# A change to a kernel

A Trainium2 kernel in Tile for eight cores. Each change is traced through the code before it is run; then its result is given, and at the end why.

## The inputs

From the reference program:

~~~python
kernel_name = 'mk_sandwich_d1_jaxref_r8_a65bbf'
~~~

The reference program's inputs, by name, type and shape, before any split over the cores:

~~~text
L0_attn_x: bfloat16 [4, 512, 256]
L0_attn_Wq: bfloat16 [256, 256]
L0_attn_Wk: bfloat16 [256, 256]
L0_attn_Wv: bfloat16 [256, 256]
L0_attn_Wo: bfloat16 [256, 256]
L0_ffn_gate_w: bfloat16 [16, 256]
L0_ffn_expert_gate_up: bfloat16 [16, 352, 256]
L0_ffn_expert_down: bfloat16 [16, 256, 176]
L0_ffn_shared_gate_up: bfloat16 [1408, 256]
L0_ffn_shared_down: bfloat16 [256, 704]
L0_ffn_shared_gate_vec: bfloat16 [1, 256]
~~~

## The kernel

This version passes the check below.

~~~python
import numpy as np
from concourse import mybir
import concourse.bass as bass
F16 = mybir.dt.float16
BF = mybir.dt.bfloat16
F32 = mybir.dt.float32
I32 = mybir.dt.int32
ACT = mybir.ActivationFunctionType
ALU = mybir.AluOpType
EPS = 1e-5
G8 = [list(range(8))]
NT = 28
def input_shard_spec():
    return {
        "L0_attn_x": (("core_a", "core_b"), None, None),
        "L0_ffn_expert_gate_up": (("core_a", "core_b", "hbm"), None, None),
        "L0_ffn_expert_down": (("core_a", "core_b", "hbm"), None, None),
    }
def _constants():
    ident = np.eye(128, dtype=np.float32)
    perm = np.zeros((128, 256), np.float32)
    for hd in range(8):
        for d in range(16):
            perm[16 * hd + d, 32 * hd + d] = 1.0
            if d % 2 == 0:
                perm[16 * hd + d + 1, 32 * hd + 16 + d] = -1.0
            else:
                perm[16 * hd + d - 1, 32 * hd + 16 + d] = 1.0
    r = np.arange(128)
    fold = ((r[:, None] // 32 == r[None, :] // 32) & (r[:, None] % 16 == r[None, :] % 16)).astype(np.float32)
    p88 = np.zeros((128, 88), np.float32)
    for e in range(2):
        for gu in range(2):
            for t in range(22):
                p88[44 * e + 22 * gu + t, 44 * (t // 11) + 22 * e + 11 * gu + t % 11] = 1.0
    c1 = np.concatenate([perm, ident], 1)
    c2 = np.concatenate([fold, p88], 1)
    inv = 10000.0 ** (-np.arange(0, 16, 2, dtype=np.float32) / 16.0)
    ang = np.arange(512, dtype=np.float32)[:, None] * inv[None, :].astype(np.float32)
    cos, sin = np.cos(ang), np.sin(ang)
    tab = np.zeros((128, 512), np.float32)
    for p in range(128):
        d = p % 32
        tab[p] = cos[:, d // 2] if d < 16 else sin[:, (d - 16) // 2]
    by_half = []
    for h in range(2):
        m = (np.arange(128)[:, None] <= 2 * np.arange(64)[None, :] + h).astype(np.float32)
        by_half.append(np.concatenate([tab[:, h::2], m], 1))
    f = np.float16
    return c1.astype(f), c2.astype(f), tab.astype(f), np.stack(by_half).astype(f)
def kernel(tc, ins, outs):
    nc = tc.nc
    ET = mybir.EngineType
    with tc.manual_schedule(engines={ET.PE, ET.Activation, ET.DVE}):
        _body(tc, nc, ins, outs)
def _body(tc, nc, ins, outs):
    c1_np, c2_np, tab_np, hq_np = _constants()
    c1_d = nc.inline_tensor(c1_np, name="c1")
    c2_d = nc.inline_tensor(c2_np, name="c2")
    tab_d = nc.inline_tensor(tab_np, name="rope")
    hq_d = nc.inline_tensor(hq_np, name="rope_half")
    x_d = ins["L0_attn_x"]
    out_d = outs[0]
    with tc.sbuf_pool(name="sb", bufs=1) as sb, tc.sbuf_pool(name="wk", bufs=3) as wk, \
            tc.psum_pool(name="ps", bufs=1) as ps:
        def big(name):
            return ps.tile([128, 2, 512], F32, name=name, tag="big", bufs=3)
        def one(name, tag="one"):
            return ps.tile([128, 512], F32, name=name, tag=tag, bufs=1)
        nc.scalar.preload_act_table_set("natural_log_exp_and_others")
        xt = [sb.tile([128, 2, 256], BF, name="xt%d" % t) for t in range(2)]
        c1 = sb.tile([128, 384], F16, name="c1")
        c2 = sb.tile([128, 216], F16, name="c2")
        tab = sb.tile([128, 512], F16, name="tab")
        wn = {nm: sb.tile([128, 2, 256], BF, name="w" + nm) for nm in ("k", "q", "v", "o")}
        def load_x(t):
            nc.sync.dma_start(out=xt[t][:], in_=x_d[0, 256 * t:256 * t + 256, :].rearrange("(j p) d -> p j d", p=128))
        def load_w(nm, eng):
            eng.dma_start(out=wn[nm][:], in_=ins["L0_attn_W" + nm].rearrange("(b p) i -> p b i", p=128))
        load_x(0)
        nc.scalar.dma_start(out=c1[:], in_=c1_d[:, :])
        load_x(1)
        load_w("q", nc.scalar)
        load_w("k", nc.scalar)
        nc.scalar.dma_start(out=tab[:], in_=tab_d[:, :])
        load_w("v", nc.scalar)
        warm = sb.tile([128, 512], BF, name="warm")
        nc.vector.memset(warm[:], 0.0)
        pid = nc.sync.partition_id()
        h = nc.sync.snap(pid % 2)
        hq = sb.tile([128, 320], F16, name="hq")
        nc.sync.dma_start(out=hq[:], in_=hq_d[bass.ds(h, 1)].rearrange("o p c -> (o p) c"))
        dve_h = nc.vector.snap(nc.vector.partition_id() % 2)
        VA = [sb.tile([128, 2, 16, 17], F16, name="VA%d" % t) for t in range(2)]
        eps = sb.tile([128, 1], F32, name="eps")
        nc.gpsimd.memset(eps[:], EPS)
        nc.gpsimd.dma_start(out=c2[:], in_=c2_d[:, :])
        for t in range(2):
            nc.gpsimd.memset(VA[t][:, :, :, 16:17], 1.0)
        gnat = sb.tile([88, 8, 256], BF, name="gnat")
        nc.sync.dma_start(out=gnat[:], in_=ins["L0_ffn_expert_gate_up"].rearrange("e (q j) h -> (e q) j h", j=8))
        snat = sb.tile([88, 2, 256], BF, name="snat")
        nc.sync.dma_start(out=snat[:], in_=ins["L0_ffn_shared_gate_up"].rearrange("(g c q) h -> c q g h", g=2, c=8)[bass.ds(pid, 1)].rearrange("o q g h -> (o q) g h"))
        dnat = sb.tile([128, 2, 2, 176], BF, name="dnat")
        for e in range(2):
            nc.gpsimd.dma_start(out=dnat[:, :, e, :], in_=ins["L0_ffn_expert_down"][e].rearrange("(hh p) i -> p hh i", p=128))
        sdnat = sb.tile([128, 2, 96], BF, name="sdnat")
        nc.gpsimd.memset(sdnat[:, :, 88:96], 0.0)
        nc.sync.dma_start(out=sdnat[:, :, 0:88], in_=ins["L0_ffn_shared_down"].rearrange("(hh p) (c q) -> c p hh q", p=128, c=8)[bass.ds(pid, 1)].rearrange("o p hh q -> (o p) hh q"))
        load_w("o", nc.sync)
        xq = sb.tile([128, 2, 256], BF, name="xq")
        nc.sync.dma_start(out=xq[:], in_=x_d[0].rearrange("(t p g) d -> g p t d", g=2, p=128)[bass.ds(h, 1)].rearrange("o p t d -> (o p) t d"))
        gw = sb.tile([17, 256], BF, name="gw")
        nc.sync.dma_start(out=gw[0:16, :], in_=ins["L0_ffn_gate_w"][:, :])
        nc.sync.dma_start(out=gw[16:17, :], in_=ins["L0_ffn_shared_gate_vec"][:, :])
        GS = sb.tile([128, 16, 4, 6], BF, name="GS")
        GA = [sb.tile([128, 16, 4, 11], BF, name="GA%d" % i) for i in range(2)]
        D = [sb.tile([128, 256], BF, name="D%d" % i) for i in range(4)]
        nc.gpsimd.memset(GS[:, 8:16, :, 5], 0.0)
        dre = sb.tile([128, 2, 22, 2, 8], BF, name="dre")
        perm = c1[:, 0:256]
        ident = c1[:, 256:384]
        fold = c2[:, 0:128]
        p88 = c2[0:88, 128:216]
        mask = hq[:, 256:320]
        def rsqrt_act(var, n, name):
            lv = wk.tile([128, n], F32, name="lv_" + name)
            nc.scalar.activation(out=lv[:], in_=var, func=ACT.Ln, bias=eps[:, 0:1])
            y = wk.tile([128, n], F32, name="rs_" + name)
            nc.scalar.activation(out=y[:], in_=lv[:], func=ACT.Exp, scale=-0.5)
            return y
        def rsqrt_dve(var, name):
            v = wk.tile([128, 1], F32, name="v_" + name)
            nc.vector.tensor_scalar(out=v[:], in0=var, scalar1=EPS, scalar2=256.0, op0=ALU.add, op1=ALU.mult)
            y = wk.tile([128, 1], F32, name="y_" + name)
            nc.vector.tensor_scalar(out=y[:].bitcast(I32), in0=v[:].bitcast(I32), scalar1=-0.5, scalar2=1597463007.0, op0=ALU.mult, op1=ALU.add)
            for c in (3.0, 12.0):
                a = wk.tile([128, 1], F32, name="a_" + name)
                nc.vector.scalar_tensor_tensor(out=a[:], in0=y[:], scalar=v[:, 0:1], in1=y[:], op0=ALU.mult, op1=ALU.mult)
                y2 = wk.tile([128, 1], F32, name="y2_" + name)
                nc.vector.scalar_tensor_tensor(out=y2[:], in0=a[:], scalar=c, in1=y[:], op0=ALU.subtract, op1=ALU.mult)
                y = y2
            return y
        def stats(src, mv, name):
            bs = wk.tile([128, 6], F32, name="bs_" + name)
            nc.vector.bn_stats(out=bs[:], in_=src)
            nc.vector.bn_aggr(out=mv, in_=bs[:])
        xn = [sb.tile([128, 2, 256], F16, name="xn%d" % t) for t in range(2)]
        xnT = [sb.tile([128, 2, 256], F16, name="xnT%d" % t) for t in range(2)]
        wT = {nm: sb.tile([128, 2, 512], BF, name="wT" + nm) for nm in ("k", "q")}
        wvT = sb.tile([128, 2, 256], BF, name="wvT")
        KT = [sb.tile([128, 4, 256], F16, name="KT%d" % t) for t in range(2)]
        QT = [sb.tile([128, 4, 128], F16, name="QT%d" % t) for t in range(2)]
        mv1 = [sb.tile([128, 2, 2], F32, name="mv1_%d" % t) for t in range(2)]
        rs1 = {}
        def ln1_stats(t):
            bss = []
            for j in range(2):
                bs = wk.tile([128, 6], F32, name="bs_x", tag="bs_x", bufs=4)
                nc.vector.bn_stats(out=bs[:], in_=xt[t][:, j, :])
                bss.append(bs)
            for j, bs in enumerate(bss):
                nc.vector.bn_aggr(out=mv1[t][:, j, :], in_=bs[:])
            rs1[t] = rsqrt_act(mv1[t][:, :, 1], 2, "x%d" % t)
        def ln1_apply(t):
            eng = nc.vector if t == 0 else nc.gpsimd
            for j in range(2):
                eng.tensor_scalar(out=xn[t][:, j, :], in0=xt[t][:, j, :], scalar1=mv1[t][:, j, 0:1], scalar2=rs1[t][:, j:j + 1],
                                        op0=ALU.subtract, op1=ALU.mult)
        def x_transpose(t):
            xp = one("xp")
            xpv = xp[:].bitcast(F16)[:, 0:512].rearrange("p (a b) -> p a b", a=2)
            for jj in range(2):
                for hh in range(2):
                    nc.tensor.transpose(xpv[:, hh, 128 * jj:128 * jj + 128], xn[t][:, jj, 128 * hh:128 * hh + 128], ident)
            nc.vector.tensor_copy(xnT[t][:], xpv)
        def w_prep(nm):
            wp = big("wp")
            for ih in range(2):
                for b in range(2):
                    nc.tensor.matmul(wp[:, ih, 256 * b:256 * b + 256], lhsT=wn[nm][:, b, 128 * ih:128 * ih + 128], rhs=perm, start=True, stop=True)
            nc.scalar.copy(wT[nm][:, 0, :], wp[:, 0, :])
            if nm == "q":
                nc.vector.tensor_copy(wT[nm][:, 1, :], wp[:, 1, :])
            else:
                nc.scalar.copy(wT[nm][:, 1, :], wp[:, 1, :])
        def wv_prep():
            wvp = one("wvp", "two")
            wvv = wvp[:].bitcast(F16)
            for b in range(2):
                for ih in range(2):
                    nc.tensor.transpose(wvv[:, 256 * ih + 128 * b:256 * ih + 128 * b + 128], wn["v"][:, b, 128 * ih:128 * ih + 128].bitcast(F16), ident)
            nc.scalar.copy(wvT[:], wvp[:].bitcast(BF)[:, 0:512].rearrange("p (a b) -> p a b", a=2))
        def q_proj(t):
            qp = big("qp")
            for g in range(4):
                for ih in range(2):
                    nc.tensor.matmul(qp[:, g // 2, 256 * (g % 2):256 * (g % 2) + 256], lhsT=wT["q"][:, ih, 128 * g:128 * g + 128],
                                     rhs=xnT[t][:, ih, :], start=(ih == 0), stop=(ih == 1))
            QA = wk.tile([128, 4, 128], F16, name="QA")
            src = qp[:].rearrange("p b (a c g) -> p g (b a) c", a=2, g=2)[:, bass.ds(dve_h, 1)].rearrange("p o a c -> p (o a) c")
            nc.vector.tensor_tensor(out=QA[:], in0=src, in1=hq[:, 128 * t:128 * t + 128].unsqueeze(1).to_broadcast([128, 4, 128]), op=ALU.mult)
            return QA
        def q_fold(t, QA):
            qs = one("qs", "two")
            nc.tensor.matmul(qs[:], lhsT=fold, rhs=QA[:].rearrange("p a b -> p (a b)"), start=True, stop=True)
            nc.scalar.mul(QT[t][:].rearrange("p a b -> p (a b)"), qs[:], 0.25)
        def k_proj(t):
            kp = big("kp")
            for g in range(4):
                for ih in range(2):
                    nc.tensor.matmul(kp[:, g // 2, 256 * (g % 2):256 * (g % 2) + 256], lhsT=wT["k"][:, ih, 128 * g:128 * g + 128],
                                     rhs=xnT[t][:, ih, :], start=(ih == 0), stop=(ih == 1))
            for g in (1, 3):
                nc.vector.tensor_tensor(out=KT[t][:, g - 1:g + 1, :], in0=kp[:, g // 2, :].rearrange("p (a c) -> p a c", a=2),
                                        in1=tab[:, 256 * t:256 * t + 256].unsqueeze(1).to_broadcast([128, 2, 256]), op=ALU.mult)
        def v_proj(t):
            vp = big("vp")[:, 0, :]
            for j in range(2):
                for ih in range(2):
                    nc.tensor.matmul(vp[:, 256 * j:256 * j + 256], lhsT=xnT[t][:, ih, 128 * j:128 * j + 128], rhs=wvT[:, ih, :], start=(ih == 0), stop=(ih == 1))
            nc.scalar.copy(VA[t][:, :, :, 0:16], vp.rearrange("p (j h d) -> p j h d", j=2, d=16))
        def prep_gate_up(hh):
            gp = big("gp")
            gv = gp[:].bitcast(F16)
            for j in range(8):
                nc.tensor.transpose(gv[:, 0, 88 * j:88 * j + 88], gnat[:, j, 128 * hh:128 * hh + 128].bitcast(F16), p88)
            for gu in range(2):
                nc.tensor.transpose(gv[:, 1, 88 * gu:88 * gu + 88], snat[:, gu, 128 * hh:128 * hh + 128].bitcast(F16), ident[0:88, 0:88])
            gb = gp[:].bitcast(BF)
            ssrc = gb[:, 1, 0:176].rearrange("p (g q) -> p g q", g=2)
            nc.vector.tensor_copy(GS[:, :, 2 * hh:2 * hh + 2, 0:5], ssrc[:, :, 0:80].rearrange("p g (m q) -> p q g m", m=5))
            nc.vector.tensor_copy(GS[:, 0:8, 2 * hh:2 * hh + 2, 5], ssrc[:, :, 80:88].rearrange("p g q -> p q g"))
            src = gb[:, 0, 0:704].rearrange("p (j r e c) -> p r e j c", j=8, r=2, e=2)
            for grp in range(2):
                dst = GA[grp][:, :, 2 * hh:2 * hh + 2, :].rearrange("p (e j) g t -> p e j (g t)", e=2)
                nc.vector.tensor_copy(dst, src[:, grp])
        def prep_down():
            for hh in range(2):
                nc.gpsimd.tensor_copy(dre[:, hh], dnat[:, hh].rearrange("p e (t j) -> p t e j", j=8))
            dp = big("dp")
            dv = dp[:].bitcast(F16)
            db = dp[:].bitcast(BF)
            for hh in range(2):
                nc.tensor.transpose(dv[0:96, 1, 128 * hh:128 * hh + 128], sdnat[:, hh, :].bitcast(F16), ident)
            for gr in range(3):
                n = (128, 128, 96)[gr]
                for hh in range(2):
                    src = dre[:, hh].rearrange("p t e j -> p (t e j)")[:, 128 * gr:128 * gr + n].bitcast(F16)
                    nc.tensor.transpose(dv[0:n, 0, 256 * gr + 128 * hh:256 * gr + 128 * hh + 128], src, ident)
            nc.vector.tensor_copy(D[3][0:96, :], db[0:96, 1, 0:256])
            for gr in range(3):
                n = (128, 128, 96)[gr]
                nc.vector.tensor_copy(D[gr][0:n, :], db[0:n, 0, 256 * gr:256 * gr + 256])
        GSall = sb.tile([128, 8 * 16, 4, 6], BF, name="GSall")
        GAall = [sb.tile([128, 8 * 16, 4, 11], BF, name="GAall%d" % i) for i in range(2)]
        DS = sb.tile([128, 6, 256], BF, name="DS")
        DA = sb.tile([128, 8, 256], BF, name="DA")
        DB = sb.tile([128, 8, 256], BF, name="DB")
        DC = sb.tile([128, 6, 256], BF, name="DC")
        def send_weights():
            gpat = "R p c -> S p R c"
            dpat = "R (t p) f -> S (R p) t f"
            def gop(dst, src):
                return (dst[:].rearrange("p (r q) a t -> p r (q a t)", r=8), src[:].rearrange("p q a t -> p (q a t)"), gpat, dst)
            sends = [gop(GSall, GS), (DS[:], D[3][0:96, :], dpat, DS), gop(GAall[0], GA[0]), (DA[:], D[0][:], dpat, DA),
                     gop(GAall[1], GA[1]), (DB[:], D[1][:], dpat, DB), (DC[:], D[2][0:96, :], dpat, DC)]
            with tc.collective(replica_groups=G8, shared_outs=[s[3][:] for s in sends], sems=7) as cc:
                incs = [cc.remote_dma_broadcast_einops(d, s, remote_sem=cc.sems[i], repeat=pat, sizes={"p": 16} if pat is dpat else None) for i, (d, s, pat, _) in enumerate(sends)]
                for i, s in enumerate(sends):
                    cc.wait_inc(cc.sems[i], incs[i], acquire=[s[3][:]])
        def w_gu(t, k, hh):
            if t >= 22:
                return GSall[:, :, 2 * hh + k, t - 22]
            return GAall[t // 11][:, :, 2 * hh + k, t % 11]
        def w_d(t):
            if t >= 22:
                return DS[:, t - 22, :]
            return (DA, DB, DC)[t // 8][:, t % 8, :]
        WoT = sb.tile([128, 2, 256], BF, name="WoT")
        gwT = sb.tile([128, 2, 17], BF, name="gwT")
        def wo_prep():
            op_ = one("op_", "two")
            ov = op_[:].bitcast(F16)
            for b in range(2):
                for hh in range(2):
                    nc.tensor.transpose(ov[:, 256 * hh + 128 * b:256 * hh + 128 * b + 128], wn["o"][:, b, 128 * hh:128 * hh + 128].bitcast(F16), ident)
            for hh in range(2):
                nc.tensor.transpose(ov[:, 512 + 32 * hh:512 + 32 * hh + 17], gw[:, 128 * hh:128 * hh + 128].bitcast(F16), ident[0:17, 0:17])
            ob_ = op_[:].bitcast(BF)
            nc.vector.tensor_copy(WoT[:], ob_[:, 0:512].rearrange("p (a b) -> p a b", a=2))
            nc.vector.tensor_copy(gwT[:], ob_[:, 512:576].rearrange("p (a b) -> p a b", a=2)[:, :, 0:17])
        NB = {0: (128, 64), 1: (128, 128, 128, 64)}
        W = {0: 192, 1: 448}
        def att_scores(t, g):
            res = []
            for pr in range(2):
                sx = big("sx")
                for kb in range(len(NB[t])):
                    n = NB[t][kb]
                    for i in range(2):
                        rows = slice(64 * pr + 32 * i, 64 * pr + 32 * i + 32)
                        nc.tensor.matmul(sx[:, i, 128 * kb:128 * kb + n], lhsT=KT[kb // 2][rows, g, 128 * (kb % 2):128 * (kb % 2) + 128], rhs=QT[t][rows, g, 128 - n:128],
                                         start=True, stop=True, tile_position=(64 * pr + 32 * i, 0))
                px = wk.tile([128, 2, W[t]], BF, name="px%d" % t, tag="px%d" % t, bufs=6)
                nc.scalar.activation(out=px[:], in_=sx[:, :, 0:W[t]], func=ACT.Exp)
                vx = px[:, :, W[t] - 192:W[t]].rearrange("p i (a c) -> p i a c", c=64)[:, :, 0:3:2, :]
                nc.vector.tensor_tensor(out=vx, in0=vx, in1=mask.unsqueeze(1).unsqueeze(1).to_broadcast([128, 2, 2, 64]), op=ALU.mult)
                res.append(px)
            return res
        def att_pv(t, g, pxs, po):
            nb = len(NB[t])
            for j in range(4):
                hd = 4 * g + j
                px, i = pxs[j // 2], j % 2
                for kb in range(nb):
                    n = NB[t][kb]
                    nc.tensor.matmul(po[128 - n:128, hd, 0:17], lhsT=px[:, i, 128 * kb:128 * kb + n], rhs=VA[kb // 2][:, kb % 2, hd, :],
                                     start=(kb == 0), stop=(kb == nb - 1), skip_group_check=True, tile_position=(0, 128 - n))
        x1 = [sb.tile([128, 256], F32, name="x1_%d" % t) for t in range(2)]
        x1c = [sb.tile([128, 256], F32, name="x1c_%d" % t) for t in range(2)]
        xn2T = [sb.tile([128, 2, 128], F16, name="xn2T%d" % t) for t in range(2)]
        cwsg = [sb.tile([128, 2, 128], BF, name="cwsg%d" % t) for t in range(2)]
        def rsqrt_steps(var, name, out):
            v = wk.tile([128, 1], F32, name="v_" + name)
            nc.vector.tensor_scalar(out=v[:], in0=var, scalar1=EPS, scalar2=256.0, op0=ALU.add, op1=ALU.mult)
            yield "D"
            y = wk.tile([128, 1], F32, name="y_" + name)
            nc.vector.tensor_scalar(out=y[:].bitcast(I32), in0=v[:].bitcast(I32), scalar1=-0.5, scalar2=1597463007.0, op0=ALU.mult, op1=ALU.add)
            yield "D"
            for c in (3.0, 12.0):
                a = wk.tile([128, 1], F32, name="a_" + name)
                nc.vector.scalar_tensor_tensor(out=a[:], in0=y[:], scalar=v[:, 0:1], in1=y[:], op0=ALU.mult, op1=ALU.mult)
                yield "D"
                y2 = wk.tile([128, 1], F32, name="y2_" + name)
                nc.vector.scalar_tensor_tensor(out=y2[:], in0=a[:], scalar=c, in1=y[:], op0=ALU.subtract, op1=ALU.mult)
                yield "D"
                y = y2
            out.append(y)
        def ln_steps(src, name, out):
            bs = wk.tile([128, 6], F32, name="bs_" + name)
            nc.vector.bn_stats(out=bs[:], in_=src)
            yield "D"
            mv = wk.tile([128, 2], F32, name="mv_" + name)
            nc.vector.bn_aggr(out=mv[:], in_=bs[:])
            yield "D"
            out.append(mv)
            yield from rsqrt_steps(mv[:, 1:2], name, out)
        def mid(t, po, use_exp):
            nm = "m%d" % t
            rc = wk.tile([128, 16], F32, name="rc")
            nc.vector.reciprocal(out=rc[:], in_=po[:, :, 16])
            yield "D"
            an = wk.tile([128, 256], F16, name="an")
            nc.vector.tensor_tensor(out=an[:].rearrange("p (h d) -> p h d", d=16), in0=po[:, :, 0:16], in1=rc[:].unsqueeze(2).to_broadcast([128, 16, 16]), op=ALU.mult)
            yield "D"
            tp = one("tp", "two")
            tv = tp[:].bitcast(F16)
            for kk in range(2):
                nc.tensor.transpose(tv[:, 128 * kk:128 * kk + 128], an[:, 128 * kk:128 * kk + 128], ident)
            yield "P"
            aT = wk.tile([128, 256], F16, name="aT")
            nc.vector.tensor_copy(aT[:], tv[:, 0:256])
            yield "D"
            wo = one("wo", "two")
            for kk in range(2):
                nc.tensor.matmul(wo[:, 0:256], lhsT=aT[:, 128 * kk:128 * kk + 128], rhs=WoT[:, kk, :], start=(kk == 0), stop=(kk == 1))
            yield "P"
            o1, o2 = [], []
            yield from ln_steps(wo[:, 0:256], "a" + nm, o1)
            mv, rs = o1
            nc.vector.scalar_tensor_tensor(out=x1[t][:], in0=wo[:, 0:256], scalar=rs[:, 0:1], in1=xq[:, t, :], op0=ALU.mult, op1=ALU.add)
            yield "D"
            yield from ln_steps(x1[t][:], "b" + nm, o2)
            mv2, rs2 = o2
            xn2 = wk.tile([128, 256], F16, name="xn2")
            nc.vector.tensor_scalar(out=xn2[:], in0=x1[t][:], scalar1=mv2[:, 0:1], scalar2=rs2[:, 0:1], op0=ALU.subtract, op1=ALU.mult)
            yield "D"
            tp = one("tp2", "two")
            tv = tp[:].bitcast(F16)
            for kk in range(2):
                nc.tensor.transpose(tv[:, 128 * kk:128 * kk + 128], xn2[:, 128 * kk:128 * kk + 128], ident)
            yield "P"
            nc.vector.tensor_copy(xn2T[t][:], tv[:, 0:256].rearrange("p (a b) -> p a b", a=2))
            yield "X"
            lg = one("lg", "two")
            for kk in range(2):
                nc.tensor.matmul(lg[:, 0:17], lhsT=xn2T[t][:, kk, :], rhs=gwT[:, kk, :], start=(kk == 0), stop=(kk == 1))
            yield "P"
            l = wk.tile([128, 17], F32, name="l")
            nc.vector.tensor_copy(l[:], lg[:, 0:17])
            yield "D"
            m8 = wk.tile([128, 8], F32, name="m8")
            nc.vector.max(out=m8[:], in_=l[:, 0:16])
            ls = wk.tile([128, 17], F32, name="ls")
            nc.vector.tensor_scalar(out=ls[:, 16:17], in0=l[:, 16:17], scalar1=-1.0, scalar2=None, op0=ALU.mult)
            yield "D"
            nc.vector.tensor_scalar(out=ls[:, 0:16], in0=l[:, 0:16], scalar1=m8[:, 0:1], scalar2=None, op0=ALU.subtract)
            e = wk.tile([128, 17], F32, name="e")
            if use_exp:
                nc.scalar.activation(out=e[:], in_=ls[:], func=ACT.Exp)
            else:
                nc.scalar.activation(out=e[:], in_=ls[:], func=ACT.Tanh, scale=0.5)
            m4 = wk.tile([128, 8], F32, name="m4")
            nc.vector.tensor_copy(m4[:, 0:4], m8[:, 0:4])
            nc.vector.memset(m4[:, 4:8], 3.0e38)
            yield "D"
            rl = wk.tile([128, 16], F32, name="rl")
            nc.vector.match_replace(out=rl[:], in_to_replace=m4[:], in_values=l[:, 0:16], imm_value=-3.0e38)
            yield "D"
            sel = wk.tile([128, 16], F32, name="sel")
            nc.vector.tensor_tensor(out=sel[:], in0=rl[:], in1=l[:, 0:16], op=ALU.not_equal)
            yield "D"
            cwx = wk.tile([128, 2, 128], F16, name="cwx")
            sg = wk.tile([128, 1], F32, name="sg")
            if use_exp:
                s1 = wk.tile([128, 1], F32, name="s1")
                nc.vector.tensor_scalar(out=s1[:], in0=e[:, 16:17], scalar1=1.0, scalar2=None, op0=ALU.add)
                yield "D"
                nc.vector.reciprocal(out=sg[:], in_=s1[:])
                ex = e
            else:
                dn = wk.tile([128, 16], F32, name="dn")
                nc.vector.tensor_scalar(out=dn[:], in0=e[:, 0:16], scalar1=-1.0, scalar2=1.0, op0=ALU.mult, op1=ALU.add)
                nc.vector.tensor_scalar(out=sg[:], in0=e[:, 16:17], scalar1=-0.5, scalar2=0.5, op0=ALU.mult, op1=ALU.add)
                yield "D"
                nc.vector.reciprocal(out=dn[:], in_=dn[:])
                yield "D"
                ex = wk.tile([128, 16], F32, name="ex")
                nc.vector.scalar_tensor_tensor(out=ex[:], in0=e[:, 0:16], scalar=1.0, in1=dn[:], op0=ALU.add, op1=ALU.mult)
            yield "D"
            nc.vector.tensor_copy(cwx[:, 1, :], sg[:].to_broadcast([128, 128]))
            w = wk.tile([128, 16], F32, name="w")
            sm = wk.tile([128, 1], F32, name="sm")
            nc.vector.scalar_tensor_tensor(out=w[:], in0=sel[:], scalar=1.0, in1=ex[:, 0:16], op0=ALU.mult, op1=ALU.mult, accum_out=sm[:])
            yield "D"
            rr = wk.tile([128, 1], F32, name="rr")
            nc.vector.reciprocal(out=rr[:], in_=sm[:])
            yield "D"
            nc.vector.tensor_scalar(out=cwx[:, 0, :].rearrange("p (e j) -> p e j", j=8), in0=w[:].unsqueeze(2).to_broadcast([128, 16, 8]), scalar1=rr[:, 0:1], scalar2=None, op0=ALU.mult)
            yield "D"
            cp = one("cp", "two")
            cv = cp[:].bitcast(F16)
            for a in (1, 0):
                nc.tensor.transpose(cv[:, 128 * a:128 * a + 128], cwx[:, a, :], ident)
            yield "P"
            nc.vector.tensor_copy(cwsg[t][:], cv[:, 0:256].rearrange("p (a b) -> p a b", a=2))
            yield "D"
            mr = wk.tile([128, 1], F32, name="mr")
            nc.vector.tensor_tensor(out=mr[:], in0=mv[:, 0:1], in1=rs[:], op=ALU.mult)
            nc.vector.tensor_scalar(out=x1c[t][:], in0=x1[t][:], scalar1=mr[:, 0:1], scalar2=None, op0=ALU.subtract)
            yield "D"
        def adv(gen, n):
            for _ in range(n):
                if next(gen, None) is None:
                    return
        def until(gen, label):
            for got in gen:
                if got == label:
                    return
        quads = [(22, 23, 24, 25), (26, 27, 0, 1)] + [tuple(range(2 + 4 * i, 6 + 4 * i)) for i in range(5)]
        def moe_up(t, qi):
            gu = big("gu")
            for k in range(2):
                for ti, tile in enumerate(quads[qi]):
                    for hh in range(2):
                        nc.tensor.matmul(gu[:, k, 128 * ti:128 * ti + 128], lhsT=w_gu(tile, k, hh), rhs=xn2T[t][:, hh, :], start=(hh == 0), stop=(hh == 1))
            return gu
        def moe_act(t, qi, gu):
            hs = wk.tile([128, 512], BF, name="hs", tag="hs", bufs=3)
            ht = wk.tile([128, 4, 128], BF, name="ht", tag="ht", bufs=3)
            h2 = wk.tile([128, 4, 128], BF, name="h2", tag="h2", bufs=3)
            nc.scalar.activation(out=hs[:], in_=gu[:, 0, :], func=ACT.Silu)
            nc.vector.tensor_tensor(out=ht[:].rearrange("p a b -> p (a b)"), in0=gu[:, 1, :], in1=hs[:], op=ALU.mult)
            return ht, h2
        def moe_scale(t, qi, ht, h2):
            for (a, b, which) in (((0, 4, 1),), ((0, 2, 1), (2, 4, 0)))[qi] if qi < 2 else ((0, 4, 0),):
                eng = nc.vector if t == 0 and qi < 3 else nc.gpsimd
                eng.tensor_tensor(out=h2[:, a:b, :], in0=ht[:, a:b, :], in1=cwsg[t][:, which, :].unsqueeze(1).to_broadcast([128, b - a, 128]), op=ALU.mult)
        def moe_down(t, qi, h2, y):
            for ti, tile in enumerate(quads[qi]):
                nc.tensor.matmul(y[:, 0:256], lhsT=h2[:, ti, :], rhs=w_d(tile), start=(qi == 0 and ti == 0), stop=(qi == 6 and ti == 3))
        every = [sb.tile([128, 8, 256], BF, name="every%d" % t) for t in range(2)]
        def final(t, y):
            mv = wk.tile([128, 2], F32, name="mvf")
            stats(y[:, 0:256], mv[:], "f")
            rs = rsqrt_act(mv[:, 1:2], 1, "f") if t == 1 else rsqrt_dve(mv[:, 1:2], "f")
            t0 = wk.tile([128, 256], F32, name="t0")
            nc.vector.tensor_scalar(out=t0[:], in0=y[:, 0:256], scalar1=mv[:, 0:1], scalar2=rs[:, 0:1], op0=ALU.subtract, op1=ALU.mult)
            ob = wk.tile([128, 256], BF, name="ob", tag="ob", bufs=2)
            nc.vector.tensor_tensor(out=ob[:], in0=t0[:], in1=x1c[t][:], op=ALU.add)
            with tc.collective(replica_groups=G8, shared_outs=[every[t][:]], sems=1) as cc:
                inc = cc.remote_dma_broadcast_einops(every[t][:], ob[:], remote_sem=cc.sems[0], repeat="R p f -> S p R f")
                cc.wait_inc(cc.sems[0], inc, acquire=[every[t][:]])
            nc.sync.dma_start(out=out_d[:, :, :].rearrange("b (t p h) d -> t p b (h d)", t=2, h=2)[t],
                              in_=every[t][:].rearrange("p (b h) d -> p b (h d)", h=2))
        wps = big("wps")
        for i in range(8):
            nc.tensor.matmul(wps[:, 0, :], lhsT=warm[:, 0:128], rhs=warm[:], start=True, stop=True)
        ln1_stats(0)
        ln1_stats(1)
        ln1_apply(0)
        w_prep("q")
        x_transpose(0)
        w_prep("k")
        ln1_apply(1)
        x_transpose(1)
        wv_prep()
        QA = q_proj(0)
        k_proj(0)
        q_fold(0, QA)
        poA = one("poA")
        poA_ = poA[:].rearrange("p (h d) -> p h d", d=32)
        pA = [att_scores(0, 0)]
        v_proj(0)
        QA = q_proj(1)
        pA.append(att_scores(0, 1))
        att_pv(0, 0, pA[0], poA_)
        k_proj(1)
        pA.append(att_scores(0, 2))
        att_pv(0, 1, pA[1], poA_)
        q_fold(1, QA)
        pA.append(att_scores(0, 3))
        att_pv(0, 2, pA[2], poA_)
        v_proj(1)
        pB = [att_scores(1, 0)]
        att_pv(0, 3, pA[3], poA_)
        mA = mid(0, poA_, True)
        adv(mA, 2)
        prep_gate_up(0)
        prep_gate_up(1)
        wo_prep()
        adv(mA, 2)
        prep_down()
        send_weights()
        adv(mA, 1)
        pB.append(att_scores(1, 1))
        poB = one("poB")
        poB_ = poB[:].rearrange("p (h d) -> p h d", d=32)
        att_pv(1, 0, pB[0], poB_)
        adv(mA, 9)
        pB.append(att_scores(1, 2))
        until(mA, "X")
        att_pv(1, 1, pB[1], poB_)
        adv(mA, 1)
        pB.append(att_scores(1, 3))
        gus = [moe_up(0, 0)]
        adv(mA, 8)
        att_pv(1, 2, pB[2], poB_)
        until(mA, "P")
        att_pv(1, 3, pB[3], poB_)
        adv(mA, 5)
        mB = mid(1, poB_, False)
        adv(mB, 2)
        ys = {}
        def moe(t, ups, gen, plan):
            hs = {}
            for qi in range(9):
                p = plan.get(qi, (0, 0, 0))
                if qi < 7:
                    if qi not in ups:
                        ups[qi] = moe_up(t, qi)
                    adv(gen, p[0])
                    ht, h2 = moe_act(t, qi, ups[qi])
                    adv(gen, p[1])
                    moe_scale(t, qi, ht, h2)
                    hs[qi] = h2
                if qi >= 2:
                    if qi == 2:
                        ys[t] = one("y%d" % t, "one" if t == 0 else "two")
                    moe_down(t, qi - 2, hs[qi - 2], ys[t])
                adv(gen, p[2])
        moe(0, {0: gus[0]}, mB, {0: (0, 0, 0), 1: (1, 1, 0), 2: (1, 2, 3), 3: (2, 2, 2), 4: (2, 2, 2), 5: (2, 2, 2), 6: (0, 0, 0), 7: (1, 1, 0)})
        ups = {0: moe_up(1, 0)}
        until(mB, "P")
        ups[1] = moe_up(1, 1)
        adv(mB, 100)
        def fin(t):
            final(t, ys[t])
            yield "D"
        moe(1, ups, fin(0), {1: (0, 1, 0)})
        nc.scalar.preload_act_table_set("natural_log_exp_and_others")
        final(1, ys[1])
~~~

## The check

Each version is built for the chip and then run in the instruction-level simulator with its race detector on. The run must end, and the outputs must be finite and agree with the reference within bounds. A version can fail by a data race, a semaphore race, a deadlock, NaN or inf, wrong values, a read of memory that it has not written, or a refusal by the build. The simulator fills memory that was never written with NaN and refuses most reads of bytes that still belong to an earlier tile. Tile gives a tile its slot at its first write; tiles of one tag take their slots in the order in which the code first writes them, while other ready work may be reordered; a deadlock over slots is found when the kernel is built. The race detector takes semaphore waits and drains, with what follows from them, as order. Queue order serves between TensorE's matmuls and transposes, except in the row-tile case below; on another engine it does not order a compute instruction's write after an earlier compute instruction's read, whatever the distance. It also counts as data races, when nothing orders them, two engines on one PSUM bank and 32-partition quadrant, reads included; two matmuls from different row tiles of one tiling mode into one bank and quadrant; and two Pool instructions in which different Q7 cores both read or both write the same 16 partitions, the cores being counted from each operand's start partition. A wait on an engine's compute instruction covers its earlier compute instructions. Most reads of SBUF or PSUM bytes last written under another tensor's name are refused, padding included.

## Change 1, to the kernel above

~~~diff
--- before.py
+++ after.py
@@ -98,21 +98,21 @@
         for t in range(2):
             nc.gpsimd.memset(VA[t][:, :, :, 16:17], 1.0)
         gnat = sb.tile([88, 8, 256], BF, name="gnat")
+        snat = sb.tile([88, 2, 256], BF, name="snat")
+        dnat = sb.tile([128, 2, 2, 176], BF, name="dnat")
+        sdnat = sb.tile([128, 2, 96], BF, name="sdnat")
+        xq = sb.tile([128, 2, 256], BF, name="xq")
+        gw = sb.tile([17, 256], BF, name="gw")
+        nc.sync.dma_start(out=snat[:], in_=ins["L0_ffn_shared_gate_up"].rearrange("(g c q) h -> c q g h", g=2, c=8)[bass.ds(pid, 1)].rearrange("o q g h -> (o q) g h"))
+        nc.sync.dma_start(out=sdnat[:, :, 0:88], in_=ins["L0_ffn_shared_down"].rearrange("(hh p) (c q) -> c p hh q", p=128, c=8)[bass.ds(pid, 1)].rearrange("o p hh q -> (o p) hh q"))
+        nc.gpsimd.memset(sdnat[:, :, 88:96], 0.0)
+        load_w("o", nc.sync)
         nc.sync.dma_start(out=gnat[:], in_=ins["L0_ffn_expert_gate_up"].rearrange("e (q j) h -> (e q) j h", j=8))
-        snat = sb.tile([88, 2, 256], BF, name="snat")
-        nc.sync.dma_start(out=snat[:], in_=ins["L0_ffn_shared_gate_up"].rearrange("(g c q) h -> c q g h", g=2, c=8)[bass.ds(pid, 1)].rearrange("o q g h -> (o q) g h"))
-        dnat = sb.tile([128, 2, 2, 176], BF, name="dnat")
         for e in range(2):
             nc.gpsimd.dma_start(out=dnat[:, :, e, :], in_=ins["L0_ffn_expert_down"][e].rearrange("(hh p) i -> p hh i", p=128))
-        sdnat = sb.tile([128, 2, 96], BF, name="sdnat")
-        nc.gpsimd.memset(sdnat[:, :, 88:96], 0.0)
-        nc.sync.dma_start(out=sdnat[:, :, 0:88], in_=ins["L0_ffn_shared_down"].rearrange("(hh p) (c q) -> c p hh q", p=128, c=8)[bass.ds(pid, 1)].rearrange("o p hh q -> (o p) hh q"))
-        load_w("o", nc.sync)
-        xq = sb.tile([128, 2, 256], BF, name="xq")
+        nc.gpsimd.dma_start(out=gw[0:16, :], in_=ins["L0_ffn_gate_w"][:, :])
+        nc.gpsimd.dma_start(out=gw[16:17, :], in_=ins["L0_ffn_shared_gate_vec"][:, :])
         nc.sync.dma_start(out=xq[:], in_=x_d[0].rearrange("(t p g) d -> g p t d", g=2, p=128)[bass.ds(h, 1)].rearrange("o p t d -> (o p) t d"))
-        gw = sb.tile([17, 256], BF, name="gw")
-        nc.sync.dma_start(out=gw[0:16, :], in_=ins["L0_ffn_gate_w"][:, :])
-        nc.sync.dma_start(out=gw[16:17, :], in_=ins["L0_ffn_shared_gate_vec"][:, :])
         GS = sb.tile([128, 16, 4, 6], BF, name="GS")
         GA = [sb.tile([128, 16, 4, 11], BF, name="GA%d" % i) for i in range(2)]
         D = [sb.tile([128, 256], BF, name="D%d" % i) for i in range(4)]
@@ -163,9 +163,8 @@
                 nc.vector.bn_aggr(out=mv1[t][:, j, :], in_=bs[:])
             rs1[t] = rsqrt_act(mv1[t][:, :, 1], 2, "x%d" % t)
         def ln1_apply(t):
-            eng = nc.vector if t == 0 else nc.gpsimd
             for j in range(2):
-                eng.tensor_scalar(out=xn[t][:, j, :], in0=xt[t][:, j, :], scalar1=mv1[t][:, j, 0:1], scalar2=rs1[t][:, j:j + 1],
+                nc.vector.tensor_scalar(out=xn[t][:, j, :], in0=xt[t][:, j, :], scalar1=mv1[t][:, j, 0:1], scalar2=rs1[t][:, j:j + 1],
                                         op0=ALU.subtract, op1=ALU.mult)
         def x_transpose(t):
             xp = one("xp")
@@ -220,38 +219,51 @@
                 for ih in range(2):
                     nc.tensor.matmul(vp[:, 256 * j:256 * j + 256], lhsT=xnT[t][:, ih, 128 * j:128 * j + 128], rhs=wvT[:, ih, :], start=(ih == 0), stop=(ih == 1))
             nc.scalar.copy(VA[t][:, :, :, 0:16], vp.rearrange("p (j h d) -> p j h d", j=2, d=16))
-        def prep_gate_up(hh):
-            gp = big("gp")
-            gv = gp[:].bitcast(F16)
-            for j in range(8):
-                nc.tensor.transpose(gv[:, 0, 88 * j:88 * j + 88], gnat[:, j, 128 * hh:128 * hh + 128].bitcast(F16), p88)
-            for gu in range(2):
-                nc.tensor.transpose(gv[:, 1, 88 * gu:88 * gu + 88], snat[:, gu, 128 * hh:128 * hh + 128].bitcast(F16), ident[0:88, 0:88])
-            gb = gp[:].bitcast(BF)
-            ssrc = gb[:, 1, 0:176].rearrange("p (g q) -> p g q", g=2)
-            nc.vector.tensor_copy(GS[:, :, 2 * hh:2 * hh + 2, 0:5], ssrc[:, :, 0:80].rearrange("p g (m q) -> p q g m", m=5))
-            nc.vector.tensor_copy(GS[:, 0:8, 2 * hh:2 * hh + 2, 5], ssrc[:, :, 80:88].rearrange("p g q -> p q g"))
-            src = gb[:, 0, 0:704].rearrange("p (j r e c) -> p r e j c", j=8, r=2, e=2)
+        def prep_shared():
+            sp_ = big("sp_")
+            sv, sbv = sp_[:].bitcast(F16), sp_[:].bitcast(BF)
+            for hh in range(2):
+                for gu in range(2):
+                    nc.tensor.transpose(sv[:, 0, 256 * hh + 88 * gu:256 * hh + 88 * gu + 88], snat[:, gu, 128 * hh:128 * hh + 128].bitcast(F16), ident[0:88, 0:88])
+                nc.tensor.transpose(sv[0:96, 1, 128 * hh:128 * hh + 128], sdnat[:, hh, :].bitcast(F16), ident)
+            yield "P"
+            for hh in range(2):
+                ssrc = sbv[:, 0, 256 * hh:256 * hh + 176].rearrange("p (g q) -> p g q", g=2)
+                nc.vector.tensor_copy(GS[:, :, 2 * hh:2 * hh + 2, 0:5], ssrc[:, :, 0:80].rearrange("p g (m q) -> p q g m", m=5))
+                nc.vector.tensor_copy(GS[:, 0:8, 2 * hh:2 * hh + 2, 5], ssrc[:, :, 80:88].rearrange("p g q -> p q g"))
+                yield "D"
+            nc.vector.tensor_copy(D[3][0:96, :], sbv[0:96, 1, 0:256])
+            yield "D"
+        def prep_gate_up():
+            gps = []
+            for hh in range(2):
+                gp = one("gp", "two") if hh == 0 else big("gp")[:, 0, :]
+                gv = (gp[:] if hh == 0 else gp).bitcast(F16)
+                for j in range(8):
+                    nc.tensor.transpose(gv[:, 88 * j:88 * j + 88], gnat[:, j, 128 * hh:128 * hh + 128].bitcast(F16), p88)
+                gps.append((gp[:] if hh == 0 else gp).bitcast(BF))
+                yield "P"
             for grp in range(2):
-                dst = GA[grp][:, :, 2 * hh:2 * hh + 2, :].rearrange("p (e j) g t -> p e j (g t)", e=2)
-                nc.vector.tensor_copy(dst, src[:, grp])
+                for hh in range(2):
+                    src = gps[hh][:, 0:704].rearrange("p (j r e c) -> p r e j c", j=8, r=2, e=2)
+                    dst = GA[grp][:, :, 2 * hh:2 * hh + 2, :].rearrange("p (e j) g t -> p e j (g t)", e=2)
+                    nc.vector.tensor_copy(dst, src[:, grp])
+                    yield "D"
         def prep_down():
             for hh in range(2):
                 nc.gpsimd.tensor_copy(dre[:, hh], dnat[:, hh].rearrange("p e (t j) -> p t e j", j=8))
-            dp = big("dp")
-            dv = dp[:].bitcast(F16)
-            db = dp[:].bitcast(BF)
-            for hh in range(2):
-                nc.tensor.transpose(dv[0:96, 1, 128 * hh:128 * hh + 128], sdnat[:, hh, :].bitcast(F16), ident)
+            dp = one("dp", "two")
+            dv, db = dp[:].bitcast(F16), dp[:].bitcast(BF)
             for gr in range(3):
                 n = (128, 128, 96)[gr]
                 for hh in range(2):
                     src = dre[:, hh].rearrange("p t e j -> p (t e j)")[:, 128 * gr:128 * gr + n].bitcast(F16)
-                    nc.tensor.transpose(dv[0:n, 0, 256 * gr + 128 * hh:256 * gr + 128 * hh + 128], src, ident)
-            nc.vector.tensor_copy(D[3][0:96, :], db[0:96, 1, 0:256])
+                    nc.tensor.transpose(dv[0:n, 256 * gr + 128 * hh:256 * gr + 128 * hh + 128], src, ident)
+            yield "P"
             for gr in range(3):
                 n = (128, 128, 96)[gr]
-                nc.vector.tensor_copy(D[gr][0:n, :], db[0:n, 0, 256 * gr:256 * gr + 256])
+                nc.vector.tensor_copy(D[gr][0:n, :], db[0:n, 256 * gr:256 * gr + 256])
+                yield "D"
         GSall = sb.tile([128, 8 * 16, 4, 6], BF, name="GSall")
         GAall = [sb.tile([128, 8 * 16, 4, 11], BF, name="GAall%d" % i) for i in range(2)]
         DS = sb.tile([128, 6, 256], BF, name="DS")
@@ -288,8 +300,8 @@
             for hh in range(2):
                 nc.tensor.transpose(ov[:, 512 + 32 * hh:512 + 32 * hh + 17], gw[:, 128 * hh:128 * hh + 128].bitcast(F16), ident[0:17, 0:17])
             ob_ = op_[:].bitcast(BF)
-            nc.vector.tensor_copy(WoT[:], ob_[:, 0:512].rearrange("p (a b) -> p a b", a=2))
-            nc.vector.tensor_copy(gwT[:], ob_[:, 512:576].rearrange("p (a b) -> p a b", a=2)[:, :, 0:17])
+            nc.scalar.copy(WoT[:], ob_[:, 0:512].rearrange("p (a b) -> p a b", a=2))
+            nc.scalar.copy(gwT[:], ob_[:, 512:576].rearrange("p (a b) -> p a b", a=2)[:, :, 0:17])
         NB = {0: (128, 64), 1: (128, 128, 128, 64)}
         W = {0: 192, 1: 448}
         def att_scores(t, g):
@@ -302,12 +314,14 @@
                         rows = slice(64 * pr + 32 * i, 64 * pr + 32 * i + 32)
                         nc.tensor.matmul(sx[:, i, 128 * kb:128 * kb + n], lhsT=KT[kb // 2][rows, g, 128 * (kb % 2):128 * (kb % 2) + 128], rhs=QT[t][rows, g, 128 - n:128],
                                          start=True, stop=True, tile_position=(64 * pr + 32 * i, 0))
-                px = wk.tile([128, 2, W[t]], BF, name="px%d" % t, tag="px%d" % t, bufs=6)
+                px = wk.tile([128, 2, W[t]], BF, name="px%d" % t, tag="px%d" % t, bufs=8)
                 nc.scalar.activation(out=px[:], in_=sx[:, :, 0:W[t]], func=ACT.Exp)
+                res.append(px)
+            return res
+        def att_mask(t, pxs):
+            for px in pxs:
                 vx = px[:, :, W[t] - 192:W[t]].rearrange("p i (a c) -> p i a c", c=64)[:, :, 0:3:2, :]
                 nc.vector.tensor_tensor(out=vx, in0=vx, in1=mask.unsqueeze(1).unsqueeze(1).to_broadcast([128, 2, 2, 64]), op=ALU.mult)
-                res.append(px)
-            return res
         def att_pv(t, g, pxs, po):
             nb = len(NB[t])
             for j in range(4):
@@ -346,7 +360,7 @@
             yield "D"
             out.append(mv)
             yield from rsqrt_steps(mv[:, 1:2], name, out)
-        def mid(t, po, use_exp):
+        def mid(t, po, use_exp=False):
             nm = "m%d" % t
             rc = wk.tile([128, 16], F32, name="rc")
             nc.vector.reciprocal(out=rc[:], in_=po[:, :, 16])
@@ -466,13 +480,6 @@
                     for hh in range(2):
                         nc.tensor.matmul(gu[:, k, 128 * ti:128 * ti + 128], lhsT=w_gu(tile, k, hh), rhs=xn2T[t][:, hh, :], start=(hh == 0), stop=(hh == 1))
             return gu
-        def moe_act(t, qi, gu):
-            hs = wk.tile([128, 512], BF, name="hs", tag="hs", bufs=3)
-            ht = wk.tile([128, 4, 128], BF, name="ht", tag="ht", bufs=3)
-            h2 = wk.tile([128, 4, 128], BF, name="h2", tag="h2", bufs=3)
-            nc.scalar.activation(out=hs[:], in_=gu[:, 0, :], func=ACT.Silu)
-            nc.vector.tensor_tensor(out=ht[:].rearrange("p a b -> p (a b)"), in0=gu[:, 1, :], in1=hs[:], op=ALU.mult)
-            return ht, h2
         def moe_scale(t, qi, ht, h2):
             for (a, b, which) in (((0, 4, 1),), ((0, 2, 1), (2, 4, 0)))[qi] if qi < 2 else ((0, 4, 0),):
                 eng = nc.vector if t == 0 and qi < 3 else nc.gpsimd
@@ -482,11 +489,17 @@
                 nc.tensor.matmul(y[:, 0:256], lhsT=h2[:, ti, :], rhs=w_d(tile), start=(qi == 0 and ti == 0), stop=(qi == 6 and ti == 3))
         every = [sb.tile([128, 8, 256], BF, name="every%d" % t) for t in range(2)]
         def final(t, y):
-            mv = wk.tile([128, 2], F32, name="mvf")
-            stats(y[:, 0:256], mv[:], "f")
-            rs = rsqrt_act(mv[:, 1:2], 1, "f") if t == 1 else rsqrt_dve(mv[:, 1:2], "f")
+            if t == 0:
+                o = []
+                yield from ln_steps(y[:, 0:256], "f0", o)
+                mv, rs = o
+            else:
+                mv = wk.tile([128, 2], F32, name="mvf")
+                stats(y[:, 0:256], mv[:], "f")
+                rs = rsqrt_act(mv[:, 1:2], 1, "f")
             t0 = wk.tile([128, 256], F32, name="t0")
             nc.vector.tensor_scalar(out=t0[:], in0=y[:, 0:256], scalar1=mv[:, 0:1], scalar2=rs[:, 0:1], op0=ALU.subtract, op1=ALU.mult)
+            yield "D"
             ob = wk.tile([128, 256], BF, name="ob", tag="ob", bufs=2)
             nc.vector.tensor_tensor(out=ob[:], in0=t0[:], in1=x1c[t][:], op=ALU.add)
             with tc.collective(replica_groups=G8, shared_outs=[every[t][:]], sems=1) as cc:
@@ -494,6 +507,7 @@
                 cc.wait_inc(cc.sems[0], inc, acquire=[every[t][:]])
             nc.sync.dma_start(out=out_d[:, :, :].rearrange("b (t p h) d -> t p b (h d)", t=2, h=2)[t],
                               in_=every[t][:].rearrange("p (b h) d -> p b (h d)", h=2))
+            yield "D"
         wps = big("wps")
         for i in range(8):
             nc.tensor.matmul(wps[:, 0, :], lhsT=warm[:, 0:128], rhs=warm[:], start=True, stop=True)
@@ -502,82 +516,104 @@
         ln1_apply(0)
         w_prep("q")
         x_transpose(0)
+        ln1_apply(1)
         w_prep("k")
-        ln1_apply(1)
         x_transpose(1)
         wv_prep()
+        pS = prep_shared()
+        adv(pS, 1)
         QA = q_proj(0)
+        adv(pS, 3)
         k_proj(0)
         q_fold(0, QA)
         poA = one("poA")
         poA_ = poA[:].rearrange("p (h d) -> p h d", d=32)
         pA = [att_scores(0, 0)]
         v_proj(0)
+        att_mask(0, pA[0])
+        pA.append(att_scores(0, 1))
         QA = q_proj(1)
-        pA.append(att_scores(0, 1))
         att_pv(0, 0, pA[0], poA_)
+        att_mask(0, pA[1])
+        pA.append(att_scores(0, 2))
         k_proj(1)
-        pA.append(att_scores(0, 2))
         att_pv(0, 1, pA[1], poA_)
+        att_mask(0, pA[2])
         q_fold(1, QA)
         pA.append(att_scores(0, 3))
         att_pv(0, 2, pA[2], poA_)
         v_proj(1)
         pB = [att_scores(1, 0)]
+        att_mask(0, pA[3])
+        wo_prep()
         att_pv(0, 3, pA[3], poA_)
-        mA = mid(0, poA_, True)
+        pG = prep_gate_up()
+        adv(pG, 2)
+        mA = mid(0, poA_)
         adv(mA, 2)
-        prep_gate_up(0)
-        prep_gate_up(1)
-        wo_prep()
-        adv(mA, 2)
-        prep_down()
-        send_weights()
+        adv(pG, 2)
+        pB.append(att_scores(1, 1))
         adv(mA, 1)
-        pB.append(att_scores(1, 1))
+        att_mask(1, pB[0])
+        adv(pG, 2)
+        adv(mA, 1)
         poB = one("poB")
         poB_ = poB[:].rearrange("p (h d) -> p h d", d=32)
+        adv(mA, 1)
         att_pv(1, 0, pB[0], poB_)
-        adv(mA, 9)
         pB.append(att_scores(1, 2))
+        adv(mA, 6)
+        att_mask(1, pB[1])
+        adv(mA, 3)
+        att_pv(1, 1, pB[1], poB_)
+        pB.append(att_scores(1, 3))
+        pD = prep_down()
+        adv(mA, 4)
+        adv(pD, 1)
+        adv(mA, 2)
+        att_mask(1, pB[2])
+        adv(pD, 3)
+        send_weights()
         until(mA, "X")
-        att_pv(1, 1, pB[1], poB_)
-        adv(mA, 1)
-        pB.append(att_scores(1, 3))
-        gus = [moe_up(0, 0)]
-        adv(mA, 8)
         att_pv(1, 2, pB[2], poB_)
-        until(mA, "P")
+        gus = {0: moe_up(0, 0)}
+        att_mask(1, pB[3])
         att_pv(1, 3, pB[3], poB_)
-        adv(mA, 5)
-        mB = mid(1, poB_, False)
+        adv(mA, 2)
+        mB = mid(1, poB_)
         adv(mB, 2)
-        ys = {}
-        def moe(t, ups, gen, plan):
-            hs = {}
-            for qi in range(9):
-                p = plan.get(qi, (0, 0, 0))
-                if qi < 7:
-                    if qi not in ups:
-                        ups[qi] = moe_up(t, qi)
-                    adv(gen, p[0])
-                    ht, h2 = moe_act(t, qi, ups[qi])
-                    adv(gen, p[1])
-                    moe_scale(t, qi, ht, h2)
-                    hs[qi] = h2
-                if qi >= 2:
-                    if qi == 2:
-                        ys[t] = one("y%d" % t, "one" if t == 0 else "two")
-                    moe_down(t, qi - 2, hs[qi - 2], ys[t])
+        gus[1] = moe_up(0, 1)
+        adv(mA, 100)
+        ys, h2s, hts = {}, {}, {}
+        plan = {1: (1, 0, 1), 2: (1, 0, 3), 3: (0, 2, 3), 4: (0, 2, 3), 5: (0, 2, 3), 6: (1, 1, 0), 7: (1, 1, 2), 8: (0, 4, 4), 9: (1, 2, 0)}
+        fplan = {10: (0, 1, 2), 11: (0, 2, 3), 12: (0, 2, 9)}
+        gen = mB
+        LAG = 3
+        for k in range(14 + LAG):
+            t, qi = k // 7, k % 7
+            if k == 10:
+                adv(mB, 100)
+                gen = final(0, ys[0])
+            p = plan.get(k, fplan.get(k, (0, 0, 0)))
+            if k < 14:
+                if k not in gus:
+                    gus[k] = moe_up(t, qi)
+                adv(gen, p[0])
+                hs = wk.tile([128, 512], BF, name="hs", tag="hs", bufs=4)
+                nc.scalar.activation(out=hs[:], in_=gus[k][:, 0, :], func=ACT.Silu)
+                adv(gen, p[1])
+                ht = wk.tile([128, 4, 128], BF, name="ht", tag="ht", bufs=5)
+                nc.vector.tensor_tensor(out=ht[:].rearrange("p a b -> p (a b)"), in0=gus[k][:, 1, :], in1=hs[:], op=ALU.mult)
                 adv(gen, p[2])
-        moe(0, {0: gus[0]}, mB, {0: (0, 0, 0), 1: (1, 1, 0), 2: (1, 2, 3), 3: (2, 2, 2), 4: (2, 2, 2), 5: (2, 2, 2), 6: (0, 0, 0), 7: (1, 1, 0)})
-        ups = {0: moe_up(1, 0)}
-        until(mB, "P")
-        ups[1] = moe_up(1, 1)
-        adv(mB, 100)
-        def fin(t):
-            final(t, ys[t])
-            yield "D"
-        moe(1, ups, fin(0), {1: (0, 1, 0)})
-        nc.scalar.preload_act_table_set("natural_log_exp_and_others")
-        final(1, ys[1])
+                hts[k] = ht
+            for kk in {7: (), 8: (), 9: (7, 8, 9)}.get(k, (k,) if k < 14 else ()):
+                h2s[kk] = wk.tile([128, 4, 128], BF, name="h2", tag="h2", bufs=6)
+                moe_scale(kk // 7, kk % 7, hts[kk], h2s[kk])
+            if k >= LAG:
+                kk = k - LAG
+                if kk % 7 == 0:
+                    ys[kk // 7] = one("y%d" % (kk // 7), "one" if kk == 0 else "two")
+                moe_down(kk // 7, kk % 7, h2s[kk], ys[kk // 7])
+            if k == 13:
+                nc.scalar.preload_act_table_set("natural_log_exp_and_others")
+        adv(final(1, ys[1]), 100)
~~~

### Trace

**Step 1. The hunks in order.**
- Loads: `snat`, `sdnat` and `wn["o"]` move ahead of `gnat`. The two `gw` DMAs move from `nc.sync` to `nc.gpsimd`.
- `ln1_apply`: `t == 1` moves from Pool to DVE.
- `prep_shared` is new (one `big` tile). `prep_gate_up` and `prep_down` become generators; `gp` for `hh == 0` and `dp` now use tag `two`.
- `wo_prep`: the two evacuations move from DVE to ACT.
- `att_scores` loses its mask, which becomes `att_mask`; `px` gets 8 slots.
- `mid`: both calls now take the Tanh branch.
- `moe_act` is inlined: `hs` 4, `ht` 5, `h2` 6 slots. `final` becomes a generator.
- Main sequence: reordered, with one loop over `k = 0..16`, `LAG = 3`.

**Step 2. Load hunk.** Are the names used before they exist? `pid` and `h` are snapped above, and all five tiles are created before their DMAs. `sdnat` has a DMA on columns 0:88 and a Pool memset on 88:96, disjoint and together complete. `gw` takes 16 rows plus 1 row, with no transpose, so a Pool DMA is legal.

**Step 3. `prep_shared` indices.** Bitcast, `sv` is [128, 2, 1024]. Writes in bank 0 cover 0..175 and 256..431; reads are `256 * hh:256 * hh + 176`, the same ranges. In bank 1, rows 0:96, columns 0:256 are written and read. Counts and starts are even, so the paired two-byte writes of a PE transpose, as the Trainium skill's PSUM page describes them, land where addressed. `adv(pS, 1)` emits the transposes and `adv(pS, 3)` emits hh 0, hh 1 and `D[3]`. All of `GS` and `D[3][0:96, :]` is therefore written; Pool's memset fills `GS[:, 8:16, :, 5]`.

**Step 4. `prep_gate_up` and `prep_down`.** `gv` is a [128, 1024] view of one bank; 8 × 88 = 704 columns are written and 704 are read. The `c` factor is 704/32 = 22, matching `(g t)` = 2 × 11. In `dp` the columns reach 256·2 + 256 = 768 ≤ 1024; with gr 2, rows 0:96 are written and read. All four copies of `pG` come out: two P, then 2 + 2 D. `pD` gives 1 P and 3 D. `send_weights()` follows the last of them, so every source is written first.

**Step 5. Tag `two`, one slot: can it deadlock?** The order is `wvp, qs, qs, op_, gp, tp, wo, dp, tp2, lg, cp` of `mA`, then those of `mB`, then `y1`.

The suspicious point is `gp`. The code writes `tp` (third step of `mA`) before `adv(pG, 2)` emits the two grp 1 copies, and grp 1 of hh 0 still reads `gp`. PE must stop at the `tp` transposes until DVE has run that copy. DVE's stream there is `rc`, `an`, grp 0 twice, `att_mask(1, pB[0])`, grp 1 twice, then `aT`. The mask needs the exps of `att_scores(1, 0)`, whose matmuls precede on PE; grp 1 needs `gp` transposes that also precede. Nothing before `aT` depends on `tp`, so the wait is one-directional and ends.

Numbering `mid`'s yields: `wo` is 5 and its last read, `x1`, is 14. The advances are 2, 1, 1, 1, 6, 3 = 14; then `adv(mA, 4)` = 18, and only then `dp`. `dp`'s copies precede `until(mA, "X")`, which writes `tp2` (24). `mA` is exhausted, `cwsg[0]` included, before `mB` passes 2. No cycle.

**Step 6. Tags `one` and `big`.** `poB` is first written by `att_pv(1, 0)`; `poA`'s readers `rc` and `an` come earlier. `y0` is first written at k = 3, after `adv(mB, 2)` read `poB`. For `big`, `gp` of hh 1 holds one of three slots while `sx` of `att_scores(1, 1)` takes two, released by ACT's earlier exps. The next `sx` needs only exp (1,1) or grp 1. `qp` and `kp` each wait on copies that ACT or DVE issue without needing later PE work. Banks remain 3·2 + 1 + 1 = 8.

**Step 7. Masks and `px`.** Does any `att_pv` read unmasked data? `att_mask(0, pA[g])` precedes `att_pv(0, g)` for g = 0, 1, 2, 3. For t = 1, `pB[0]`, `pB[1]`, `pB[2]`, `pB[3]` are each masked before their PV. Eight `px` per t fit eight slots without reuse. `q_fold(1)` and `k_proj(1)` both precede `att_scores(1, 0)`, and `v_proj(1)` precedes every t = 1 PV.

**Step 8. ACT evacuations and Tanh.** ACT reads bf16 from PSUM into SBUF, which the Trainium skill's PSUM page permits for any dtype. `gwT` reads 512..528 and 544..560, both written. Values: with z = l − max ≤ 0, (1 + tanh(z/2))/(1 − tanh(z/2)) = exp z, and the denominator is in [1, 2]. `ls[16]` is −l, so 0.5 − 0.5·tanh(−l/2) is the sigmoid. All 17 columns of `ls` are written. Finite and the same function.

**Step 9. The loop's generator counts.** `xn2T[1]` (yield 25) and `cwsg[1]` (yield 39) must be emitted before their readers.
- `mB` starts at 2. k = 1: +2 = 4; k = 2: +4 = 8; k = 3, 4, 5: +5 each = 23; k = 6: +2 = 25. `moe_up(1, 0)` is emitted at k = 7, after yield 25.
- k = 7: +4 = 29; k = 8: +8 = 37; k = 9: 38 before Silu, 40 before `ht`. Then `(7, 8, 9)` scales 7, 8 and 9, after `cwsg[1]` at 39.

The margin at both places is zero but sufficient.

**Step 10. Slots and downs in the loop.** At k = 9 live `ht` are at most 7, 8, 9 plus Pool's pending ones; `ht` 12 reuses 7's slot, and 7's scale does not need 12. `h2` 9 reuses slot 3, whose down was at k = 6. Downs run kk = 0 at k = 3, 6 at k = 9, 7 at k = 10, 13 at k = 16. `ys[1]` opens at k = 10, after `adv(mB, 100)`; its slot's `cp` was read at 39. `start` and `stop` fall on qi 0/ti 0 and qi 6/ti 3.

ACT reads `gu` bank 0 and DVE bank 1, so those reads do not share a bank.

**Step 11. `final`.** `final(0, ys[0])` starts at k = 10, after kk = 6 at k = 9. It has 10 yields: 3 at k = 10, 5 at k = 11, 2 at k = 12 within `(0, 2, 9)`, and it ends. `x1c[0]` came from the exhausted `mA`. The final `adv(..., 100)` drains t = 1. The table preload follows Silu 13 on ACT and precedes Ln.

**Step 12. Space and Pool.** Growth is 3584 + 1536 for `px` and 1024 + 2048 + 3072 for `hs`, `ht`, `h2`, about 11 KiB. The large tiles of `sb` come to about 100 KiB, far from 208. Pool compute operands all start at partition 0, so the core split is the same in each.

**Step 13. Weighing.** No fault was found. The riskiest new access is the `tp` write into `gp`'s slot while grp 1 is still to come; it is closed by the third `adv(pG, 2)`, whose copies need nothing later on PE. The next is `cwsg[1]` at k = 9, closed by `9: (1, 2, 0)`. How the builder's scheduler treats a slot released by a later-coded instruction is the main remaining doubt. The forecast is that this version will pass.

Verdict before the run: it passes the check (chance of passing: 82 in 100).

### Result

The version passed the check.

## Why change 1 passed

A near version read memory that it had not written, or went out of bounds:

~~~text
concourse.bass_interp.WorkerFailure: Worker process crashed during simulation: 1 (exit code 1), 2 (exit code 1), 3 (exit code 1), 4 (exit code 1), 5 (exit code 1), 6 (exit code 1), 7 (exit code 1), 8 (exit code 1)
Worker 1 raised RuntimeError: Attempt to read data for sbuf tensor cwsg1_191 (id: 63) accessed memory that's uninitialized
(The other workers' errors are in this exception's `raised`, and on stderr.)
~~~

From that version to this one:

~~~diff
--- before.py
+++ after.py
@@ -585,6 +585,6 @@
         gus[1] = moe_up(0, 1)
         adv(mA, 100)
-        ys, h2s = {}, {}
-        plan = {1: (1, 0, 1), 2: (1, 0, 3), 3: (0, 2, 3), 4: (0, 2, 3), 5: (0, 2, 3), 6: (1, 1, 0), 7: (1, 1, 2), 8: (0, 3, 3), 9: (0, 3, 2)}
+        ys, h2s, hts = {}, {}, {}
+        plan = {1: (1, 0, 1), 2: (1, 0, 3), 3: (0, 2, 3), 4: (0, 2, 3), 5: (0, 2, 3), 6: (1, 1, 0), 7: (1, 1, 2), 8: (0, 4, 4), 9: (1, 2, 0)}
         fplan = {10: (0, 1, 2), 11: (0, 2, 3), 12: (0, 2, 9)}
         gen = mB
@@ -606,7 +606,8 @@
                 nc.vector.tensor_tensor(out=ht[:].rearrange("p a b -> p (a b)"), in0=gus[k][:, 1, :], in1=hs[:], op=ALU.mult)
                 adv(gen, p[2])
-                h2 = wk.tile([128, 4, 128], BF, name="h2", tag="h2", bufs=6)
-                moe_scale(t, qi, ht, h2)
-                h2s[k] = h2
+                hts[k] = ht
+            for kk in {7: (), 8: (), 9: (7, 8, 9)}.get(k, (k,) if k < 14 else ()):
+                h2s[kk] = wk.tile([128, 4, 128], BF, name="h2", tag="h2", bufs=6)
+                moe_scale(kk // 7, kk % 7, hts[kk], h2s[kk])
             if k >= LAG:
                 kk = k - LAG
~~~

The weakest point is Pool's reading of `cwsg[1]`, the gate weights of the second token half, while `mB` is still producing them between tiles. In `mid`, the copy into `cwsg[t]` precedes the 39th yield. `mB` enters the loop at 2 and reaches 25 after k = 6, 29 after k = 7, 37 after k = 8 and 40 at k = 9, before that trip's `ht`.

The line that holds is `for kk in {7: (), 8: (), 9: (7, 8, 9)}.get(k, (k,) if k < 14 else ())`. Trips 7 and 8 emit no scale, and all three scales come at k = 9, after 39.

The near version scaled inside each trip. At k = 7 it stood at 29, and at k = 8 at 35 with `8: (0, 3, 3)`, so its Pool multiply read `cwsg[1]` before any write was emitted. The message names `cwsg1_191` as uninitialized, and the lines that differ between the two versions are the plan, the new dict `hts` with `hts[k] = ht`, and this loop. Its plan also reached 40 by k = 9, so the deferral, not the new counts, makes the difference.

In the kernel before, `adv(mB, 100)` stood before `moe(1, ups, fin(0), {1: (0, 1, 0)})`. `h2s[7]` is ready at k = 9, and its `moe_down` comes at k = 10, since `LAG = 3`.

On a chip. No chip run of this version is shown, and a pass in the simulator leaves that open.

The trace in hindsight. The forecast was right. Step 9 decided it: its yield numbers 25 and 39 and the running counts 25, 29, 37 and 40 recount correctly.

Step 9 is false in "The margin at both places is zero": that holds for `xn2T[1]` (25 against 25), but `cwsg[1]` stands at 40 against 39, a margin of one.

Step 13 is true but incomplete in "closed by `9: (1, 2, 0)`": those advances do carry `mB` from 37 past 39 at k = 9, but the near plan `9: (0, 3, 2)` also reaches 40 by the end of trip 9, and that version failed. The loop that delays tiles 7 and 8 is what puts their reads after 39.

The result settles the doubt about the builder's treatment of `gp` and `tp` in one slot of tag `two`: the build found no cycle.

To carry over. When a generator's steps are interleaved with a pipelined loop, number its yields and check that the total advanced before each consumer reaches the yield after the producing write, especially for the first tiles of the new half.
